# A change to a kernel

A Trainium2 kernel in raw Bass. Each change is traced through the code before it is run; then its result is given, and at the end why.

## The inputs

From the reference program:

~~~python
kernel_name = 'mk_sandwich_d1_jaxref_r8_9ef7e9'
~~~

The reference program's inputs, by name, type and shape:

~~~text
L0_attn_x: float32 [16, 512, 128]
L0_attn_w_qkv: float32 [384, 128]
L0_attn_b_qkv: float32 [384]
L0_attn_w_g1: float32 [8, 128]
L0_attn_b_g1: float32 [8]
L0_attn_w_g2: float32 [128, 8]
L0_attn_b_g2: float32 [128]
L0_attn_w_out: float32 [128, 128]
L0_attn_b_out: float32 [128]
L0_attn_ln_g: float32 [128]
L0_attn_ln_b: float32 [128]
L0_ffn_router_w: float32 [8, 128]
L0_ffn_rg: float32 [8, 128, 512]
L0_ffn_ru: float32 [8, 128, 512]
L0_ffn_rd: float32 [8, 512, 128]
L0_ffn_sg: float32 [128, 1024]
L0_ffn_su: float32 [128, 1024]
L0_ffn_sd: float32 [1024, 128]
~~~

## The kernel

This version passes the check below. Parts that the changes do not touch are left out, as marked.

~~~python
from contextlib import ExitStack
import concourse.bass as bass
from concourse import mybir
ALU = mybir.AluOpType
ACT = mybir.ActivationFunctionType
AX = mybir.AxisListType
F32 = mybir.dt.float32
F32R = mybir.dt.float32r
BF16 = mybir.dt.bfloat16
U32 = mybir.dt.uint32
ts = bass.ts
ds = bass.ds
P = 128
H = 128
LN_EPS = 1e-5
RMS_EPS = 1.1920929e-07
HEAD_DIM = 8
def build(nc, x, w_qkv_t, b_qkv, b_qkv_t, w_g1, b_g1, w_g2_t, b_g2, w_out_t, b_out, ln_g, ln_b,
          router_t, rg, ru, rd, sg, su, sd, out):
    B, N, _ = x.shape
    J = N // P
    E = rg.shape[0]
# ... lines 23 to 25 left out
    CS = IS // P
    CAP = max(int(1.25 * B * N / E), 1)
    SLOTS = E * CAP
    BLOCKS = [(a, min(N, CAP - a)) for a in range(0, CAP, N)]
    NBLK = len(BLOCKS)
    K = 2
    LAG = 3
# ... lines 33 to 35 left out
    with ExitStack() as ctx:
# ... lines 37 to 40 left out
        bank = [ctx.enter_context(nc.psum_tensor(f"bank{i}", [P, 512], F32)) for i in range(8)]
        passed = sem("passed")
        def alone(eng):
            eng.sem_inc(passed, 1)
        def need(eng, s, count):
            if not isinstance(count, int) or count > 0:
                eng.wait_ge(s, count)
        res = sb("res", [P, B * N])
        xf_hi = sb("xf_hi", [P, B * N], F32R)
        xf_lo = sb("xf_lo", [P, B * N], F32R)
        slots = sb("slots", [P, B * K * J], U32)
        wts = sb("wts", [P, B * K * J])
        ident = sb("ident", [P, P])
        mhalf = sb("mhalf", [P, 3 * J])
        shared = sb("shared", [P, B // 2 * N])
# ... lines 56 to 64 left out
        with ExitStack() as c1:
            def sb1(name, shape, dt=F32):
                return c1.enter_context(nc.sbuf_tensor("a_" + name, shape, dt))
# ... lines 68 to 71 left out
            wo_c = sb1("wo_c", [P, H])
# ... lines 73 to 80 left out
            lnb = sb1("lnb", [P, 1])
            bv_row = sb1("bv_row", [P, H])
# ... lines 83 to 89 stand in the diff
            head_mask = sb1("head_mask", [P, H])
            identb = sb1("identb", [P, P], BF16)
# ... lines 92 to 97 left out
            ve = sb1("ve", [P, 2 * J])
            rs = sb1("rs", [P, 2 * J])
# ... lines 100 to 103 left out
            q_t = sb1("q_t", [P, N])
            ek_t = sb1("ek_t", [P, N])
            ek = sb1("ek", [P, N])
# ... lines 107 to 111 left out
            a_t = sb1("a_t", [P, H])
            kv = sb1("kv", [P, H])
            kvh = sb1("kvh", [P, H])
            kv_sum = sb1("kv_sum", [P, 1])
            kvm = sb1("kvm", [P, H])
            squares = ek
            ssq_o = sb1("ssq_o", [P, J])
            ssq_y = sb1("ssq_y", [P, J])
            wide = sb1("wide", [P, 8 * N])
            s_raw = wide[:, 0:3 * IS]
            on, oa, u = (wide[:, k * N:(k + 1) * N] for k in range(3))
            xf = [wide[:, k * N:(k + 1) * N] for k in (3, 4)]
# ... lines 124 to 128 left out
            ve3 = sb1("ve3", [P, J])
            rs3 = sb1("rs3", [P, J])
            st4 = sb1("st4", [P, J * 6])
            mv4 = sb1("mv4", [P, J * 2])
# ... lines 133 to 147 left out
            placed = sb1("placed", [P, J * E])
            picked = sb1("picked", [P, K * J * E])
            slotf = sb1("slotf", [P, K * J])
            slot_now = [sb1(f"slot_now{q}", [P, K * J], U32) for q in range(2)]
            dl = sb1("dl", [P, J])
            dls = sb1("dls", [P, J])
            tw = sb1("tw", [P, J])
            h_hi = [sb1(f"h_hi{q}", [P, N], F32R) for q in range(RING)]
# ... lines 156 to 162 stand in the diff
                     "ve3 rs3 res st4 mv4 ve4 rs4 ms1 ms2 xf xfT_ps xf_hi xf_lo "
                     "lgt_ps lgt lg_ps lg top topi dl oh mask newly taken takenb rank_ps place "
# ... lines 165 to 171 left out
            FILLS = SLOTS * H // P // 1024 + 1
# ... lines 173 to 226 left out
            def _(g):
# ... lines 228 to 250 left out
                def power(dst, src, ready, done, n, width):
                    g.wait_ge(S[ready], n + 1)
                    g.tensor_tensor(dst[:, 0:width], src[:, 0:width], mhalf[:, 0:width], ALU.pow).then_inc(S[done], 1)
                def low(m, c):
                    g.wait_ge(S["hhi"], m * CS + c + 1)
                    need(g, S["down"], m * CS + c - RING + 1)
                    g.tensor_tensor(h_lo[c % RING][:, :], hid[c % 2], h_hi[c % RING][:, :].bitcast(F32),
                                    ALU.subtract).then_inc(S["hlo_odd"], 1)
                def scatter(q, cs):
                    for c in cs:
                        g.indirect_dma_start(
                            out=slot_x, out_offset=bass.IndirectOffsetOnAxis(ap=slot_now[q][:, c:c + 1], axis=0),
                            in_=tile_of(xf[q], c % J), in_offset=None,
# ... lines 264 to 294 stand in the diff
            def _(act):
# ... lines 296 to 301 stand in the diff
                    act.wait_ge(S[ready], n + 1)
                    for j in range(J):
                        o = nc.scalar.activation(tile_of(squares, j), tile_of(oy_ps, j), ACT.Square,
                                                 accum_out=ssq[:, j:j + 1])
                    o.then_inc(S[done], 1)
                def silu(m, c):
                    act.wait_ge(S["gate"], m * CS + c + 1)
                    need(act, S["hid"], m * CS + c)
                    nc.scalar.activation(gated, gate_ps[:, :], ACT.Silu).then_inc(S["silu"], 1)
                def high(m, c):
                    act.wait_ge(S["hid"], m * CS + c + 1)
                    need(act, S["down"], m * CS + c - RING + 1)
                    copy(h_hi[c % RING][:, :], hid[c % 2]).then_inc(S["hhi"], 1)
                def shared_out(m):
                    act.wait_ge(S["down"], m * CS + CS)
                    need(act, S["yr_ps"], m)
# ... lines 318 to 324 stand in the diff
                def turn_xn(b):
                    act.wait_ge(S["xnT_ps"], b + 1)
                    need(act, S["g_in"], b)
                    copy(xn_t[:, :], turn_ps[:, :]).then_inc(S["xnT"], 1)
                def step(h, i, q):
                    attend, project, route, share, ahead, routed = stages(i)
                    n, r, m, c = i - 1, i - 2, h - 1, 4 * q
                    later = not (isinstance(m, int) and m == 0)
# ... lines 333 to 336 left out
                    if project:
                        act.wait_ge(S["onT_ps"], n + 1)
                        nc.scalar.activation(oa, turn_ps[:, :], ACT.Identity, bias=lnb[:, 0:1],
# ... lines 340 to 346 stand in the diff
                        act.wait_ge(S["g_in"], i + 1)
                        nc.scalar.activation(tg[q][:, :], kg_ps[:, :], ACT.Tanh, bias=bg_half[:, 0:1],
# ... lines 349 to 354 stand in the diff
                    if attend:
                        act.wait_ge(S["q_in"], i + 1)
                        nc.scalar.activation(q_t[:, :], q_ps[:, :], ACT.Silu, bias=bqkv[:, 0:1],
# ... lines 358 to 388 stand in the diff
                steps(act.Fori, step)
                weight_tanh(B - 1)
# ... lines 391 to 393 left out
            def _(v):
                v.memset(zeros, 0.0).then_inc(S["zeros_ready"], 1)
                v.memset(onesb[:, :], 1.0).then_inc(S["setup_dve"], 1)
                v.memset(ones_row[:, :], 1.0).then_inc(S["setup_dve"], 1)
                v.memset(taken[:, :], 0.0).then_inc(S["setup_dve"], 1)
                v.memset(takenb[:, :], 0.0).then_inc(S["setup_dve"], 1)
                v.memset(ve[:, :], 1.0).then_inc(S["setup_dve"], 1)
                v.wait_ge(S["setup_act"], 2)
                v.tensor_tensor(wr_lo[:, :], wr[:, :], wr_hi[:, :].bitcast(F32), ALU.subtract).then_inc(S["setup_dve"], 1)
                v.reduce_sum(wo_sum[:, :], wo_half[:, :], AX.X).then_inc(S["wo_sums"], 1)
                v.reduce_sum(bo_sum[:, :], bo_row[:, :], AX.X).then_inc(S["wo_sums"], 1)
                v.wait_ge(S["wo_sums"], 2)
# ... lines 406 to 412 stand in the diff
                                ALU.mult).then_inc(S["bg_ready"], 1)
                def res_tile(b, j):
                    return res[:, ds(b * N + j * H, H)]
                def split_shared():
                    w = s_raw[:, 2 * IS:3 * IS].rearrange("p (c h) -> p c h", h=H)
                    v.wait_ge(S["s_in"], 48)
                    v.reduce_sum(sd_sum[:, :], w, AX.X).then_inc(S["sd_sums"], 1)
# ... lines 420 to 427 left out
                def hidden(m, c):
                    v.wait_ge(S["silu"], m * CS + c + 1)
                    v.wait_ge(S["up"], m * CS + c + 1)
                    need(v, S["hlo_odd" if c % 2 else "hlo_even"], m * (CS // 2) + c // 2)
                    v.tensor_tensor(hid[c % 2], gated, up_ps[:, :], ALU.mult).then_inc(S["hid"], 1)
                def low(m, c):
                    v.wait_ge(S["hhi"], m * CS + c + 1)
                    need(v, S["down"], m * CS + c - RING + 1)
                    v.tensor_tensor(h_lo[c % RING][:, :], hid[c % 2], h_hi[c % RING][:, :].bitcast(F32),
                                    ALU.subtract).then_inc(S["hlo_even"], 1)
# ... lines 438 to 463 left out
                def step(h, i, q):
# ... lines 465 to 494 left out
                    if attend:
                        v.wait_ge(S["aT_ps"], i + 1)
                        v.tensor_copy(a_t[:, :], small_ps[:, 0:H]).then_inc(S["aT"], 1)
                    if isinstance(i, int) and i == 2:
                        v.wait_ge(S["filled"], 16 * FILLS)
                    if share:
                        hidden(m, c)
                    if attend:
# ... lines 503 to 528 stand in the diff
                        for j in range(J):
                            o = v.max_index(topi[:, 8 * j:8 * j + 8], top[:, 8 * j:8 * j + 8], lg[:, E * j:E * j + E])
# ... lines 531 to 559 stand in the diff
                        v.tensor_tensor(place[:, :], kg_ps[:, 0:J * E], expert_base[:, :],
                                        ALU.add).then_inc(S["place"], 1)
                        v.wait_ge(S["newly"], r + 1)
                        v.tensor_tensor(taken[:, :], taken[:, :], newly[:, :], ALU.add).then_inc(S["taken"], 1)
                        v.wait_ge(S["place"], r + 1)
# ... lines 565 to 606 stand in the diff
                        v.wait_ge(S["ssq_o"], i + 1)
                        v.tensor_scalar(ve_o[:, :], ssq_o[:, :], 1.0 / H, LN_EPS, ALU.mult,
                                        ALU.add).then_inc(S["ve_o"], 1)
                    if project:
                        v.wait_ge(S["rs4"], n + 1)
                        need(v, scattered[1 - q], SCATTERS * (h - 1 + q))
                        need(v, S["xfT_ps"], n - 1)
                        for j in range(J):
# ... lines 615 to 631 stand in the diff
                normalise_x(0)
                steps(v.Fori, step)
                weights_of(B - 1)
            @block.tensor
            def _(pe):
                mm = nc.tensor.matmul
                def transposes(dst, src):
                    for j in range(J):
                        o = nc.tensor.transpose(dst[:, j * P:(j + 1) * P], src[:, j * P:(j + 1) * P], ident[:, :])
                    return o
# ... lines 642 to 645 left out
                def gate(m, c):
                    need(pe, S["silu"], m * CS + c)
                    product(gate_ps[:, :], c * P, xf_hi[:, ds(m * N, N)], xf_lo[:, ds(m * N, N)], True,
                            True).then_inc(S["gate"], 1)
                def up(m, c):
                    need(pe, S["hid"], m * CS + c)
                    product(up_ps[:, :], IS + c * P, xf_hi[:, ds(m * N, N)], xf_lo[:, ds(m * N, N)], True,
                            True).then_inc(S["up"], 1)
# ... lines 654 to 659 left out
                def down_behind(m, c):
                    if c >= LAG:
                        down(m, c - LAG)
                    elif not (isinstance(m, int) and m == 0):
# ... lines 664 to 673 stand in the diff
                    n, r, m, c = i - 1, i - 2, h - 1, 4 * q
                    later = not (isinstance(m, int) and m == 0)
                    if attend:
                        pe.wait_ge(S["xnT"], i + 1)
                        need(pe, S["tanh_g"], i)
                        need(pe, S["place"], r)
                        mm(kg_ps[:, :], wqkv[:, H:2 * H], xn_t[:, :], start=True, stop=True).then_inc(S["k_in"], 1)
                        need(pe, S["silu_q"], i)
                        mm(q_ps[:, :], wqkv[:, 0:H], xn_t[:, :], start=True, stop=True).then_inc(S["q_in"], 1)
# ... lines 683 to 706 stand in the diff
                        o.then_inc(S["aT_ps"], 1)
                    if route:
                        pe.wait_ge(S["xf_lo"], r + 1)
                        need(pe, S["tanh_g"], i + 1 if attend else B)
                        need(pe, S["place"], r)
                        hi, lo = xf_hi[:, ds(r * N, N)], xf_lo[:, ds(r * N, N)]
# ... lines 713 to 730 stand in the diff
                        for j in range(J):
                            o = nc.tensor.transpose(kg_ps[:, j * E:(j + 1) * E], lgt[:, j * P:(j + 1) * P],
# ... lines 733 to 741 stand in the diff
                        rank, chosen = je(kg_ps[:, 0:J * E]), je(mask[:, :])
                        mm(rank, onesb[:, :], takenb[:, :].rearrange("p (o e) -> p o e", o=1).broadcast_to([P, J, E]),
                           start=True, stop=False, skip_group_check=True)
                        for j in range(J):
                            o = mm(rank, before[:, :], chosen[:, j:j + 1, :].broadcast_to([P, J, E]), start=False,
                                   stop=(j == J - 1), skip_group_check=True)
                            if j < J - 1:
                                mm(rank[:, j + 1:J, :], identb[:, :],
                                   chosen[:, j:j + 1, :].broadcast_to([P, J - 1 - j, E]),
# ... lines 751 to 788 stand in the diff
                mm(small_ps[:, H:H + 1], g2[:, :], bg1[:, :], start=True, stop=True).then_inc(S["wg_psum"], 1)
                pe.wait_ge(S["ident"], 7)
                pe.wait_ge(S["wg_copied"], 1)
                pe.wait_ge(S["bg_ready"], 1)
# ... lines 793 to 799 stand in the diff
        with ExitStack() as c2:
            def sb2(name, shape, dt=F32):
# ... lines 802 to 1091 left out
        with ExitStack() as c3:
# ... lines 1093 to 1130 left out
            def _(act):
                def copy(dst, src):
                    return nc.scalar.activation(dst, src, ACT.Copy)
                def silu(g, c):
                    act.wait_ge(Q["t_gate"], g * CS + c + 1)
                    need(act, Q["t_hid"], g * CS + c - 1)
                    nc.scalar.activation(gated[c % 2][:, :], gate_ps[c % 2][:, :], ACT.Silu).then_inc(Q["t_silu"], 1)
                def high(g, c):
                    act.wait_ge(Q["t_hid"], g * CS + c + 1)
                    need(act, Q["t_down"], g * CS + c - RING + 1)
                    copy(h_hi[c % RING][:, :], hid[c % 2][:, :]).then_inc(Q["t_hhi"], 1)
# ... lines 1142 to 1151 left out
                def step(g, first):
                    for c in range(CS):
                        silu(g, c)
                        if c >= 1:
                            high(g, c - 1)
                        elif not first:
# ... lines 1158 to 1165 stand in the diff
                step(1, False)
                with act.Fori(2, HB) as g:
# ... lines 1168 to 1173 stand in the diff
                def gather(w, g, cs):
                    for c in cs:
# ... lines 1176 to 1203 stand in the diff
                    need(v, gathered[w], g * GATHERS)
                    v.tensor_copy(idx[w][:, :], slots[:, ds(batch[w](g) * K * J, K * J)]).then_inc(idx_set[w], 1)
                def hidden(g, c):
                    v.wait_ge(Q["t_silu"], g * CS + c + 1)
                    v.wait_ge(Q["t_up"], g * CS + c + 1)
# ... lines 1209 to 1211 left out
                def low(g, c):
                    v.wait_ge(Q["t_hhi"], g * CS + c + 1)
                    need(v, Q["t_down"], g * CS + c - RING + 1)
                    v.tensor_tensor(h_lo[c % RING][:, :], hid[c % 2][:, :], h_hi[c % RING][:, :].bitcast(F32),
                                    ALU.subtract).then_inc(Q["t_hlo"], 1)
# ... lines 1217 to 1235 left out
                def variance(w, g):
                    v.wait_ge(ssq_done[w], g + 1)
                    return v.tensor_scalar(ve[:, w * J:(w + 1) * J], ssq[w][:, :], 1.0 / H, LN_EPS, ALU.mult, ALU.add)
# ... lines 1239 to 1248 left out
                def step(g, first, second, last):
                    for c in range(CS):
                        hidden(g, c)
                        if c >= 1:
# ... lines 1253 to 1281 stand in the diff
                step(1, False, True, False)
                with v.Fori(2, HB - 1) as g:
# ... lines 1284 to 1291 stand in the diff
                final(FRESH, HB - 1, HB + 1)
            @block.tensor
            def _(pe):
                mm = nc.tensor.matmul
# ... lines 1296 to 1366 left out
~~~

## The check

Each version is built for the chip and then run in the instruction-level simulator with its race detector on. The run must end, and the outputs must be finite and agree with the reference within bounds. A version can fail by a data race, a semaphore race, a deadlock, NaN or inf, wrong values, a read of memory that it has not written, or a refusal by the build. The simulator fills memory that was never written with NaN and refuses most reads of bytes that still belong to an earlier tile.

## Change 1, to the kernel above

~~~diff
--- before.py
+++ after.py
@@ -83,7 +83,10 @@
             bo_row = sb1("bo_row", [1, H])
             bo_sum = sb1("bo_sum", [1, 1])
             bo_c = sb1("bo_c", [1, H])
+            bo_hi = sb1("bo_hi", [1, H], F32R)
+            bo_lo = sb1("bo_lo", [1, H], F32R)
             ones_row = sb1("ones_row", [1, P])
+            ones_r = sb1("ones_r", [1, P], F32R)
             wr = sb1("wr", [P, E])
             wr_hi = sb1("wr_hi", [P, E], F32R)
             wr_lo = sb1("wr_lo", [P, E], F32R)
@@ -156,7 +159,7 @@
             h_lo = [sb1(f"h_lo{q}", [P, N], F32R) for q in range(RING)]
             y_t = sb1("y_t", [P, N])
             turn_ps, kg_ps, q_ps, oy_ps, small_ps, gate_ps, up_ps, sy_ps = bank
-            names = ("consts ident weights zeros_ready filled setup_dve setup_act wg_psum wg_copied bg_ready wo_sums "
+            names = ("consts ident weights zeros_ready filled setup_dve setup_act wg_psum wg_copied bg_ready wo_sums bo_centred bo_hi "
                      "s_in sd_sums sd_centred s_hi_done s_lo_done "
                      "stats1 mv1 ve12 rs12 ve_o rs_o xn xnT_ps xnT q_in k_in g_in kmax kbias exp silu_q tanh_g "
                      "ekT_ps ek aT_ps aT kv_ps kvn kvh rksum kvm out_ps ssq_o on onT_ps oa u y_ps ssq_y "
@@ -264,31 +267,32 @@
                             bounds_check=SLOTS - 1, oob_is_err=False).then_inc(scattered[q], 16)
                 def step(h, i, q):
                     attend, project, route, share, ahead, routed = stages(i)
+                    if isinstance(i, int) and i == 3:
+                        g.wait_ge(S["filled"], 16 * FILLS)
                     if routed:
-                        scatter(1 - q, range(5, 8))
+                        g.wait_ge(S["slot_now"], i - 2)
+                        alone(g)
+                        scatter(1 - q, range(0, 5))
                     power(rs, ve, "ve12", "rs12", i + 1, 2 * J)
+                    if routed:
+                        scatter(1 - q, range(5, 7))
+                    if project:
+                        power(rs3, ve3, "ve3", "rs3", i - 1, J)
+                    if routed:
+                        scatter(1 - q, range(7, 8))
                     if share:
                         low(h - 1, 4 * q + 1)
                     if project:
-                        power(rs3, ve3, "ve3", "rs3", i - 1, J)
-                    if isinstance(i, int) and i == 2:
-                        g.wait_ge(S["filled"], 16 * FILLS)
-                    if route:
-                        g.wait_ge(S["slot_now"], i - 1)
-                        alone(g)
-                        scatter(q, range(0, 2))
-                    if project:
                         power(rs4, ve4, "ve4", "rs4", i - 1, J)
                     if attend:
                         power(rs_o, ve_o, "ve_o", "rs_o", i, J)
-                    if route:
-                        scatter(q, range(2, 5))
                     if share:
                         low(h - 1, 4 * q + 3)
                 g.wait_ge(S["ident"], 7)
                 power(rs, ve, "ve12", "rs12", 0, 2 * J)
                 steps(g.Fori, step)
-                scatter((B - 1) % 2, range(5, 8))
+                g.wait_ge(S["slot_now"], B)
+                scatter((B - 1) % 2, range(K * J))
                 for q in range(2):
                     g.wait_ge(scattered[q], SCATTERS * B // 2)
             @block.scalar
@@ -296,6 +300,9 @@
                 act.wait_ge(S["weights"], 12 * 16)
                 nc.scalar.activation(wr_hi[:, :], wr[:, :], ACT.Copy).then_inc(S["setup_act"], 1)
                 nc.scalar.mul(wo_half[:, :], wo[:, :], 0.5).then_inc(S["setup_act"], 1)
+                act.wait_ge(S["bo_centred"], 1)
+                nc.scalar.activation(bo_hi[:, :], bo_c[:, :], ACT.Copy).then_inc(S["bo_hi"], 1)
+                nc.scalar.activation(ones_r[:, :], ones_row[:, :], ACT.Copy).then_inc(S["bo_hi"], 1)
                 def copy(dst, src):
                     return nc.scalar.activation(dst, src, ACT.Copy)
                 def squares_of(ready, n, ssq, done):
@@ -318,7 +325,7 @@
                     copy(y_t[:, :], sy_ps[:, :]).then_inc(S["yt"], 1)
                 def shared_rows(m):
                     act.wait_ge(S["yr_ps"], m + 1)
-                    copy(shared[:, ds(m * N, N)], turn_ps[:, :]).then_inc(S["yr"], 1)
+                    copy(shared[:, ds(m * N, N)], small_ps[:, :]).then_inc(S["yr"], 1)
                 def weight_tanh(r):
                     act.wait_ge(S["dls"], r + 1)
                     nc.scalar.activation(tw[:, :], dls[:, :], ACT.Tanh, scale=0.5).then_inc(S["tanh_w"], 1)
@@ -340,7 +347,7 @@
                                              scale=lng[:, 0:1]).then_inc(S["oa"], 1)
                     if attend:
                         act.wait_ge(S["ekT_ps"], i + 1)
-                        copy(ek[:, :], turn_ps[:, :]).then_inc(S["ek"], 1)
+                        copy(ek[:, :], small_ps[:, :]).then_inc(S["ek"], 1)
                     if routed:
                         weight_tanh(r - 1)
                     if attend:
@@ -349,6 +356,8 @@
                                              scale=0.5).then_inc(S["tanh_g"], 1)
                     if share:
                         silu(m, c)
+                    if project:
+                        squares_of("y_ps", n, ssq_y, "ssq_y")
                     if route:
                         act.wait_ge(S["lgt_ps"], r + 1)
                         copy(lgt[:, :], kg_ps[0:E, :]).then_inc(S["lgt"], 1)
@@ -358,31 +367,28 @@
                                              scale=1.0).then_inc(S["silu_q"], 1)
                     if share:
                         high(m, c)
-                    if project:
-                        squares_of("y_ps", n, ssq_y, "ssq_y")
-                    if share:
                         silu(m, c + 1)
-                        high(m, c + 1)
-                        silu(m, c + 2)
                     if ahead:
                         turn_xn(i + 1)
                     if isinstance(i, int) and i == 0:
                         act.wait_ge(S["sd_centred"], 1)
                         copy(s_hi[:, :], s_raw).then_inc(S["s_hi_done"], 1)
                     if share:
-                        high(m, c + 2)
+                        high(m, c + 1)
+                    if attend:
+                        squares_of("out_ps", i, ssq_o, "ssq_o")
+                    if share:
+                        silu(m, c + 2)
                         if q == 0 and later:
                             shared_out(m - 1)
-                    if attend:
-                        squares_of("out_ps", i, ssq_o, "ssq_o")
-                    if share:
+                        high(m, c + 2)
+                    if project:
+                        act.wait_ge(S["xfT_ps"], n + 1)
+                        copy(xf_hi[:, ds(n * N, N)], turn_ps[:, :]).then_inc(S["xf_hi"], 1)
+                    if share:
+                        silu(m, c + 3)
                         if q == 0 and later:
                             shared_rows(m - 1)
-                        silu(m, c + 3)
-                    if project:
-                        act.wait_ge(S["xfT_ps"], n + 1)
-                        copy(xf_hi[:, ds(n * N, N)], turn_ps[:, :]).then_inc(S["xf_hi"], 1)
-                    if share:
                         high(m, c + 3)
                 act.wait_ge(S["bg_ready"], 1)
                 turn_xn(0)
@@ -406,7 +412,10 @@
                 v.scalar_tensor_tensor(out=wo_c[:, :], in0=wo_sum[:, 0:1].broadcast_to([P, H]), scalar=-1.0 / H,
                                        in1=wo_half[:, :], op0=ALU.mult, op1=ALU.add).then_inc(S["setup_dve"], 1)
                 v.scalar_tensor_tensor(out=bo_c[:, :], in0=bo_sum[:, 0:1].broadcast_to([1, H]), scalar=-1.0 / H,
-                                       in1=bo_row[:, :], op0=ALU.mult, op1=ALU.add).then_inc(S["setup_dve"], 1)
+                                       in1=bo_row[:, :], op0=ALU.mult, op1=ALU.add).then_inc(S["bo_centred"], 1)
+                v.wait_ge(S["bo_hi"], 2)
+                v.tensor_tensor(bo_lo[:, :], bo_c[:, :], bo_hi[:, :].bitcast(F32),
+                                ALU.subtract).then_inc(S["setup_dve"], 1)
                 v.wait_ge(S["wg_psum"], 1)
                 v.tensor_copy(wg[:, :], small_ps[:, 0:H]).then_inc(S["wg_copied"], 1)
                 v.tensor_scalar(bg_half[:, :], small_ps[:, H:H + 1], bg2[:, 0:1], 0.5, ALU.add,
@@ -503,26 +512,36 @@
                         v.wait_ge(S["kv_ps"], i + 1)
                         v.scalar_tensor_tensor(out=kv[:, :], in0=small_ps[:, 0:H], scalar=rksum[:, 0:1],
                                                in1=bv_row[:, :], op0=ALU.mult, op1=ALU.add).then_inc(S["kvn"], 1)
-                    if route:
-                        v.wait_ge(S["lg_ps"], r + 1)
-                        v.tensor_copy(lg[:, :], kg_ps[:, 0:J * E]).then_inc(S["lg"], 1)
-                    if attend:
                         v.wait_ge(S["kvn"], i + 1)
                         v.tensor_tensor_reduce(out=kvh[:, :], in0=kv[:, :], in1=head_mask[:, :], scale=1.0,
                                                scalar=0.0, op0=ALU.mult, op1=ALU.add,
                                                accum_out=kv_sum[:, 0:1]).then_inc(S["kvh"], 1)
-                    if route:
+                    if project:
+                        v.wait_ge(S["ssq_y"], n + 1)
+                        v.tensor_scalar(ve3[:, :], ssq_y[:, :], 1.0 / H, LN_EPS, ALU.mult,
+                                        ALU.add).then_inc(S["ve3"], 1)
+                    if attend:
+                        v.wait_ge(S["kvh"], i + 1)
+                        need(v, S["out_ps"], i)
+                        v.scalar_tensor_tensor(out=kvm[:, :], in0=kv_sum[:, 0:1].broadcast_to([P, H]),
+                                               scalar=-1.0 / H, in1=kvh[:, :], op0=ALU.mult,
+                                               op1=ALU.add).then_inc(S["kvm"], 1)
+                    if ahead:
+                        normalise_x(i + 1)
+                    if route:
+                        v.wait_ge(S["lg_ps"], r + 1)
+                        v.tensor_copy(lg[:, :], kg_ps[:, 0:J * E]).then_inc(S["lg"], 1)
                         v.wait_ge(S["lg"], r + 1)
                         alone(v)
                         for j in range(J):
                             o = v.max(top[:, 8 * j:8 * j + 8], lg[:, E * j:E * j + E])
                         o.then_inc(S["top"], 1)
-                    if attend:
-                        v.wait_ge(S["kvh"], i + 1)
-                        need(v, S["out_ps"], i)
-                        v.scalar_tensor_tensor(out=kvm[:, :], in0=kv_sum[:, 0:1].broadcast_to([P, H]),
-                                               scalar=-1.0 / H, in1=kvh[:, :], op0=ALU.mult,
-                                               op1=ALU.add).then_inc(S["kvm"], 1)
+                    if project:
+                        v.wait_ge(S["rs3"], n + 1)
+                        for j in range(J):
+                            o = v.scalar_tensor_tensor(out=res_tile(n, j), in0=tile_of(oy_ps, j), scalar=rs3[:, j:j + 1],
+                                                       in1=res_tile(n, j), op0=ALU.mult, op1=ALU.add)
+                        o.then_inc(S["res"], 1)
                     if route:
                         v.wait_ge(S["top"], r + 1)
                         alone(v)
@@ -531,29 +550,41 @@
                         o.then_inc(S["topi"], 1)
                         t3 = top[:, :].rearrange("p (j r) -> p j r", r=8)
                         v.tensor_tensor(dl[:, :], t3[:, :, 0], t3[:, :, 1], ALU.subtract).then_inc(S["dl"], 1)
+                    if project:
+                        v.wait_ge(S["res"], n + 1)
+                        alone(v)
+                        for j in range(J):
+                            o = v.bn_stats(st4[:, 6 * j:6 * j + 6], res_tile(n, j))
+                        o.then_inc(S["st4"], 1)
+                    if route:
                         v.wait_ge(S["topi"], r + 1)
                         i3 = topi[:, :].rearrange("p (j r) -> p j r", r=8)
                         for k in range(K):
                             o = v.tensor_tensor(je(oh[:, k * J * E:(k + 1) * J * E]), je(expert_id[:, :]),
                                                 i3[:, :, k:k + 1].broadcast_to([P, J, E]), ALU.is_equal)
                         o.then_inc(S["oh"], 1)
+                    if project:
+                        v.wait_ge(S["st4"], n + 1)
+                        alone(v)
+                        for j in range(J):
+                            o = v.bn_aggr(mv4[:, 2 * j:2 * j + 2], st4[:, 6 * j:6 * j + 6])
+                        o.then_inc(S["mv4"], 1)
+                    if route:
+                        v.wait_ge(S["oh"], r + 1)
+                        v.tensor_tensor(mask[:, :], oh[:, 0:J * E], oh[:, J * E:], ALU.add).then_inc(S["mask"], 1)
                         v.wait_ge(S["dl"], r + 1)
                         v.wait_ge(S["rs12"], i + 2)
                         v.tensor_tensor(dls[:, :], dl[:, :], rs[:, J:2 * J], ALU.mult).then_inc(S["dls"], 1)
-                        v.wait_ge(S["oh"], r + 1)
-                        v.tensor_tensor(mask[:, :], oh[:, 0:J * E], oh[:, J * E:], ALU.add).then_inc(S["mask"], 1)
-                    if share:
-                        low(m, c)
+                    if project:
+                        v.wait_ge(S["mv4"], n + 1)
+                        v.tensor_scalar(ve4[:, :], var_of(mv4), LN_EPS, None, ALU.add).then_inc(S["ve4"], 1)
                     if route:
                         v.wait_ge(S["mask"], r + 1)
                         v.tensor_reduce(newly[:, :], mask[:, :].rearrange("p (j e) -> p e j", e=E), AX.X,
                                         ALU.add).then_inc(S["newly"], 1)
                     if share:
                         hidden(m, c + 1)
-                    if project:
-                        v.wait_ge(S["ssq_y"], n + 1)
-                        v.tensor_scalar(ve3[:, :], ssq_y[:, :], 1.0 / H, LN_EPS, ALU.mult,
-                                        ALU.add).then_inc(S["ve3"], 1)
+                        low(m, c)
                     if route:
                         v.wait_ge(S["rank_ps"], r + 1)
                         v.tensor_scalar(fits[:, :], kg_ps[:, 0:J * E], float(CAP), None, ALU.is_lt)
@@ -565,42 +596,8 @@
                         v.tensor_tensor(placed[:, :], place[:, :], fits[:, :], ALU.mult).then_inc(S["placed"], 1)
                         v.wait_ge(S["taken"], r + 1)
                         v.tensor_copy(takenb[:, :], taken[:, :]).then_inc(S["takenb"], 1)
-                        v.wait_ge(S["placed"], r + 1)
-                        v.tensor_tensor(picked[:, :].rearrange("p (k c) -> p k c", k=K),
-                                        placed[:, :].rearrange("p (o c) -> p o c", o=1).broadcast_to([P, K, J * E]),
-                                        oh[:, :].rearrange("p (k c) -> p k c", k=K), ALU.mult).then_inc(S["picked"], 1)
-                        v.wait_ge(S["picked"], r + 1)
-                        v.tensor_reduce(slotf[:, :], picked[:, :].rearrange("p (c e) -> p c e", e=E), AX.X,
-                                        ALU.add).then_inc(S["slotf"], 1)
-                        v.wait_ge(S["slotf"], r + 1)
-                        v.tensor_scalar(slot_now[q][:, :], slotf[:, :], float(SLOTS), None,
-                                        ALU.add).then_inc(S["slot_now"], 1)
-                        v.tensor_scalar(slots[:, ds(r * K * J, K * J)], slotf[:, :], float(SLOTS), None,
-                                        ALU.add).then_inc(S["slots"], 1)
-                    if ahead:
-                        normalise_x(i + 1)
                     if share:
                         hidden(m, c + 2)
-                    if project:
-                        v.wait_ge(S["rs3"], n + 1)
-                        for j in range(J):
-                            o = v.scalar_tensor_tensor(out=res_tile(n, j), in0=tile_of(oy_ps, j), scalar=rs3[:, j:j + 1],
-                                                       in1=res_tile(n, j), op0=ALU.mult, op1=ALU.add)
-                        o.then_inc(S["res"], 1)
-                        v.wait_ge(S["res"], n + 1)
-                        alone(v)
-                        for j in range(J):
-                            o = v.bn_stats(st4[:, 6 * j:6 * j + 6], res_tile(n, j))
-                        o.then_inc(S["st4"], 1)
-                        v.wait_ge(S["st4"], n + 1)
-                        alone(v)
-                        for j in range(J):
-                            o = v.bn_aggr(mv4[:, 2 * j:2 * j + 2], st4[:, 6 * j:6 * j + 6])
-                        o.then_inc(S["mv4"], 1)
-                        v.wait_ge(S["mv4"], n + 1)
-                        v.tensor_scalar(ve4[:, :], var_of(mv4), LN_EPS, None, ALU.add).then_inc(S["ve4"], 1)
-                    if share:
-                        low(m, c + 2)
                     if isinstance(i, int) and i == 0:
                         split_shared()
                     if attend:
@@ -615,17 +612,34 @@
                             o = v.tensor_scalar(tile_of(xf[1 - q], j), res_tile(n, j), mean_of(mv4, j),
                                                 rs4[:, j:j + 1], ALU.subtract, ALU.mult)
                         o.then_inc(S["xf"], 1)
-                    if share:
-                        hidden(m, c + 3)
+                    if route:
+                        v.wait_ge(S["placed"], r + 1)
+                        v.tensor_tensor(picked[:, :].rearrange("p (k c) -> p k c", k=K),
+                                        placed[:, :].rearrange("p (o c) -> p o c", o=1).broadcast_to([P, K, J * E]),
+                                        oh[:, :].rearrange("p (k c) -> p k c", k=K), ALU.mult).then_inc(S["picked"], 1)
+                    if share:
+                        low(m, c + 2)
+                    if route:
+                        v.wait_ge(S["picked"], r + 1)
+                        v.tensor_reduce(slotf[:, :], picked[:, :].rearrange("p (c e) -> p c e", e=E), AX.X,
+                                        ALU.add).then_inc(S["slotf"], 1)
                     if attend:
                         v.wait_ge(S["rs_o"], i + 1)
                         need(v, S["onT_ps"], i)
                         v.tensor_tensor(jh(on), jh(oy_ps[:, :]), over_features(rs_o[:, :]),
                                         ALU.mult).then_inc(S["on"], 1)
+                    if route:
+                        v.wait_ge(S["slotf"], r + 1)
+                        v.tensor_scalar(slot_now[q][:, :], slotf[:, :], float(SLOTS), None,
+                                        ALU.add).then_inc(S["slot_now"], 1)
+                        v.tensor_scalar(slots[:, ds(r * K * J, K * J)], slotf[:, :], float(SLOTS), None,
+                                        ALU.add).then_inc(S["slots"], 1)
                     if project:
                         v.wait_ge(S["xf_hi"], n + 1)
                         v.tensor_tensor(xf_lo[:, ds(n * N, N)], turn_ps[:, :], xf_hi[:, ds(n * N, N)].bitcast(F32),
                                         ALU.subtract).then_inc(S["xf_lo"], 1)
+                    if share:
+                        hidden(m, c + 3)
                 v.wait_ge(S["ident"], 7)
                 stats_of_x(0, 0, 1)
                 moments_of_x(0).then_inc(S["ve12"], 1)
@@ -664,10 +678,11 @@
                         down(m - 1, CS + c - LAG)
                 def shared_rows(m):
                     pe.wait_ge(S["yt"], m + 1)
-                    transposes(turn_ps, y_t).then_inc(S["yr_ps"], 1)
+                    transposes(small_ps, y_t).then_inc(S["yr_ps"], 1)
                 def turn_xn(b):
                     pe.wait_ge(S["xn"], b + 1)
-                    need(pe, S["ek"], b)
+                    need(pe, S["oa"], b - 1)
+                    need(pe, S["xnT"], b)
                     transposes(turn_ps, xn).then_inc(S["xnT_ps"], 1)
                 def step(h, i, q):
                     attend, project, route, share, ahead, routed = stages(i)
@@ -683,24 +698,31 @@
                     if isinstance(i, int) and i == 2:
                         pe.wait_ge(S["s_lo_done"], 1)
                         pe.wait_ge(S["xf_lo"], 1)
-                    if share:
-                        gate(m, c)
-                        up(m, c)
                     if project:
                         pe.wait_ge(S["on"], n + 1)
                         need(pe, S["xf_lo"], n)
                         transposes(turn_ps, on).then_inc(S["onT_ps"], 1)
+                    if share:
+                        gate(m, c)
+                        up(m, c)
                     if attend:
                         pe.wait_ge(S["exp"], i + 1)
-                        if project:
-                            pe.wait_ge(S["oa"], n + 1)
-                        transposes(turn_ps, ek_t).then_inc(S["ekT_ps"], 1)
+                        need(pe, S["kvn"], i)
+                        if share and q == 1 and later:
+                            pe.wait_ge(S["yr"], m)
+                        transposes(small_ps, ek_t).then_inc(S["ekT_ps"], 1)
                         mm(kg_ps[:, :], wg[:, :], xn_t[:, :], start=True, stop=True).then_inc(S["g_in"], 1)
-                    if share:
-                        down_behind(m, c)
+                    if project:
+                        pe.wait_ge(S["u"], n + 1)
+                        for part in (bo_lo, bo_hi):
+                            mm(oy_ps[:, :], ones_r[:, :], part[:, :].rearrange("p (o h) -> p o h", o=1)
+                               .broadcast_to([1, J, H]), start=(part is bo_lo), stop=False, skip_group_check=True)
+                        for j in range(J):
+                            o = mm(tile_of(oy_ps, j), u[:, j * P:(j + 1) * P], wo_c[:, :],
+                                   start=False, stop=(j == J - 1), skip_group_check=True)
+                        o.then_inc(S["y_ps"], 1)
                     if attend:
                         pe.wait_ge(S["ek"], i + 1)
-                        need(pe, S["kvn"], i)
                         for j in range(J):
                             o = mm(small_ps[:, 0:H], tile_of(xn, j), tile_of(ek, j), start=(j == 0),
                                    stop=(j == J - 1))
@@ -713,18 +735,14 @@
                         mm(kg_ps[0:E, :], wr_lo[:, :], hi, start=True, stop=False)
                         mm(kg_ps[0:E, :], wr_hi[:, :], lo, start=False, stop=False)
                         mm(kg_ps[0:E, :], wr_hi[:, :], hi, start=False, stop=True).then_inc(S["lgt_ps"], 1)
-                    if project:
-                        pe.wait_ge(S["u"], n + 1)
-                        mm(oy_ps[:, :], ones_row[:, :], bo_c[:, :].rearrange("p (o h) -> p o h", o=1)
-                           .broadcast_to([1, J, H]), start=True, stop=False, skip_group_check=True)
-                        for j in range(J):
-                            o = mm(tile_of(oy_ps, j), u[:, j * P:(j + 1) * P], wo_c[:, :],
-                                   start=False, stop=(j == J - 1), skip_group_check=True)
-                        o.then_inc(S["y_ps"], 1)
                     if attend:
                         pe.wait_ge(S["aT"], i + 1)
                         mm(small_ps[:, 0:H], a_t[:, :], wqkv[:, 2 * H:3 * H], start=True, stop=True)\
                             .then_inc(S["kv_ps"], 1)
+                    if share:
+                        down_behind(m, c)
+                        gate(m, c + 1)
+                        up(m, c + 1)
                     if route:
                         pe.wait_ge(S["lgt"], r + 1)
                         alone(pe)
@@ -733,9 +751,19 @@
                                                     ident[0:E, 0:E])
                         o.then_inc(S["lg_ps"], 1)
                     if share:
-                        gate(m, c + 1)
-                        up(m, c + 1)
                         down_behind(m, c + 1)
+                    if ahead:
+                        turn_xn(i + 1)
+                    if attend:
+                        pe.wait_ge(S["kvm"], i + 1)
+                        pe.wait_ge(S["silu_q"], i + 1)
+                        if project:
+                            pe.wait_ge(S["res"], n + 1)
+                        for j in range(J):
+                            o = mm(tile_of(oy_ps, j), q_t[:, j * P:(j + 1) * P], kvm[:, :], start=True, stop=True)
+                        o.then_inc(S["out_ps"], 1)
+                    if share:
+                        gate(m, c + 2)
                     if route:
                         pe.wait_ge(S["mask"], r + 1)
                         need(pe, S["takenb"], r)
@@ -751,38 +779,20 @@
                                    start=False, stop=False, skip_group_check=True)
                         o.then_inc(S["rank_ps"], 1)
                     if share:
-                        gate(m, c + 2)
                         up(m, c + 2)
                         down_behind(m, c + 2)
-                    if ahead:
-                        turn_xn(i + 1)
-                    if share and q == 0 and later:
+                        gate(m, c + 3)
+                    if project:
+                        pe.wait_ge(S["xf"], n + 1)
+                        pe.wait_ge(S["oa"], n + 1)
                         if ahead:
                             pe.wait_ge(S["xnT"], i + 2)
-                        elif project:
-                            pe.wait_ge(S["oa"], n + 1)
-                        shared_rows(m - 1)
-                    if attend:
-                        pe.wait_ge(S["kvm"], i + 1)
-                        pe.wait_ge(S["silu_q"], i + 1)
-                        if project:
-                            pe.wait_ge(S["res"], n + 1)
-                        for j in range(J):
-                            o = mm(tile_of(oy_ps, j), q_t[:, j * P:(j + 1) * P], kvm[:, :], start=True, stop=True)
-                        o.then_inc(S["out_ps"], 1)
-                    if share:
-                        gate(m, c + 3)
+                        transposes(turn_ps, xf[1 - q]).then_inc(S["xfT_ps"], 1)
+                    if share:
+                        if q == 0 and later:
+                            need(pe, S["kvn"], i + 1 if attend else B)
+                            shared_rows(m - 1)
                         up(m, c + 3)
-                    if project:
-                        pe.wait_ge(S["xf"], n + 1)
-                        if ahead:
-                            pe.wait_ge(S["xnT"], i + 2)
-                        elif attend:
-                            pe.wait_ge(S["ek"], i + 1)
-                        if share and q == 0 and later:
-                            pe.wait_ge(S["yr"], m)
-                        transposes(turn_ps, xf[1 - q]).then_inc(S["xfT_ps"], 1)
-                    if share:
                         down_behind(m, c + 3)
                 pe.wait_ge(S["weights"], 12 * 16)
                 mm(small_ps[:, 0:H], g1[:, :], g2[:, :], start=True, stop=True)
@@ -793,7 +803,6 @@
                 pe.wait_ge(S["setup_dve"], 8)
                 turn_xn(0)
                 steps(pe.Fori, step)
-                pe.wait_ge(S["xf_lo"], B)
                 for c in range(CS - LAG, CS):
                     down(SHARED_1 - 1, c)
                 shared_rows(SHARED_1 - 1)
@@ -1158,8 +1167,8 @@
                             high(g - 1, CS - 1)
                         if c == LAG and not first:
                             y_copy(g - 1)
-                        if c == LAG:
-                            squares_of(KEPT, g)
+                        if c == 1 and not first:
+                            squares_of(KEPT, g - 1)
                         if c == CS - 2 and not first:
                             squares_of(FRESH, g - 1)
                 step(0, True)
@@ -1168,6 +1177,7 @@
                     step(g, False)
                 high(HB - 1, CS - 1)
                 y_copy(HB - 1)
+                squares_of(KEPT, HB - 1)
                 squares_of(FRESH, HB - 1)
             @block.gpsimd
             def _(gp):
@@ -1176,28 +1186,24 @@
                         gp.indirect_dma_start(out=tile_of(routed[w][c // J], c % J), out_offset=None, in_=slot_y,
                                               in_offset=bass.IndirectOffsetOnAxis(ap=idx[w][:, c:c + 1], axis=0),
                                               bounds_check=SLOTS, oob_is_err=False).then_inc(gathered[w], 16)
-                def step(g, first, last):
-                    if not last:
-                        gp.wait_ge(idx_set[KEPT], g + 2)
-                        gp.wait_ge(z_done[KEPT], g + 1)
+                def powers(n):
+                    gp.wait_ge(Q["t_ve"], n)
+                    gp.tensor_tensor(rs[:, :], ve[:, :], mhalf[:, 0:2 * J], ALU.pow).then_inc(Q["t_rs"], 1)
+                def step(g, first):
+                    for w in range(2):
+                        gp.wait_ge(idx_set[w], g + 1)
+                        if not first:
+                            gp.wait_ge(z_done[w], g)
                         alone(gp)
-                        gather(KEPT, g + 1, range(K * J))
-                    gp.wait_ge(idx_set[FRESH], g + 1)
-                    if not first:
-                        gp.wait_ge(z_done[FRESH], g)
-                    alone(gp)
-                    gather(FRESH, g, range(0, J))
-                    gp.wait_ge(Q["t_ve"], g + 1)
-                    gp.tensor_tensor(rs[:, :], ve[:, :], mhalf[:, 0:2 * J], ALU.pow).then_inc(Q["t_rs"], 1)
-                    gather(FRESH, g, range(J, 2 * J))
-                gp.wait_ge(idx_set[KEPT], 1)
-                gather(KEPT, 0, range(K * J))
-                step(0, True, False)
-                with gp.Fori(1, HB - 1) as g:
-                    step(g, False, False)
-                step(HB - 1, False, True)
-                gp.wait_ge(Q["t_ve"], HB + 1)
-                gp.tensor_tensor(rs[:, :], ve[:, :], mhalf[:, 0:2 * J], ALU.pow).then_inc(Q["t_rs"], 1)
+                        gather(w, g, range(0, 2))
+                        if w == KEPT and not first:
+                            powers(g)
+                        gather(w, g, range(2, K * J))
+                step(0, True)
+                with gp.Fori(1, HB) as g:
+                    step(g, False)
+                powers(HB)
+                powers(HB + 1)
             @block.vector
             def _(v):
                 def index(w, g):
@@ -1253,29 +1259,29 @@
                             low(g, c - 1)
                         elif not first:
                             low(g - 1, CS - 1)
-                        if c == 0:
-                            if not first:
-                                final(KEPT, g - 1, g)
-                            if not first and not second:
+                        if c == 0 and first:
+                            index(FRESH, g)
+                        if c == 1 and not first:
+                            o = variance(KEPT, g - 1)
+                            if not second:
+                                o = variance(FRESH, g - 2)
+                            o.then_inc(Q["t_ve"], 1)
+                        if c == 2 and not first:
+                            index(FRESH, g)
+                        if c == 3 and not first:
+                            final(KEPT, g - 1, g)
+                            if not second:
                                 final(FRESH, g - 2, g)
-                            if first:
-                                index(FRESH, g)
-                        if c == 1:
+                        if c == 4 and not first:
+                            mix_first(FRESH, g - 1)
+                        if c == 5 and not first:
+                            mix_second(FRESH, g - 1)
+                        if c == CS - 2:
                             mix_first(KEPT, g)
                             if not last:
                                 index(KEPT, g + 1)
-                        if c == 2:
+                        if c == CS - 1:
                             mix_second(KEPT, g)
-                        if c == 4 and not first:
-                            index(FRESH, g)
-                            mix_first(FRESH, g - 1)
-                        if c == 5 and not first:
-                            mix_second(FRESH, g - 1)
-                        if c == CS - 1:
-                            o = variance(KEPT, g)
-                            if not first:
-                                o = variance(FRESH, g - 1)
-                            o.then_inc(Q["t_ve"], 1)
                 index(KEPT, 0)
                 v.memset(ve[:, :], 1.0).then_inc(Q["t_ones"], 1)
                 step(0, True, False, False)
@@ -1284,8 +1290,10 @@
                     step(g, False, False, False)
                 step(HB - 1, False, False, True)
                 low(HB - 1, CS - 1)
+                variance(KEPT, HB - 1)
+                variance(FRESH, HB - 2).then_inc(Q["t_ve"], 1)
+                final(FRESH, HB - 2, HB)
                 final(KEPT, HB - 1, HB)
-                final(FRESH, HB - 2, HB)
                 mix_first(FRESH, HB - 1)
                 mix_second(FRESH, HB - 1)
                 variance(FRESH, HB - 1).then_inc(Q["t_ve"], 1)
~~~

### Trace

1. The hunks in order.
 - Setup buffers: `bo_hi`, `bo_lo` [1, H] and `ones_r` [1, P], all F32R.
 - Semaphores: `bo_centred`, `bo_hi`.
 - GpSimd step: the scatters of a batch move whole into the next step, and the powers are reordered.
 - ACT setup: two copies, to `bo_hi` and `ones_r`.
 - ACT: `shared_rows` and the `ek` copy read `small_ps` instead of `turn_ps`.
 - ACT step: `squares_of("y_ps", ...)` moves up; silu, high, out_ps squares and xf_hi are reordered.
 - DVE setup: `bo_c` signals `bo_centred`; `bo_lo` takes its `setup_dve` increment.
 - DVE step: kvm, ve3, normalise_x, res, st4, mv4, ve4, picked, slotf, slot_now and hidden move.
 - PE: `shared_rows` goes to `small_ps`; `turn_xn` has new waits; ekT goes to `small_ps`; the y product moves before aT with F32R bias matmuls; out_ps, rank, xfT and turn_xn move; the final `xf_lo` wait goes.
 - Last part (c3): KEPT squares, gathers, powers, variance, index, mix and final are rescheduled.

2. Setup counts. `setup_dve` gets 5 memsets, `wr_lo` (6), `wo_c` (7) and now `bo_lo` (8); PE still waits `setup_dve` 8. ACT waits `bo_centred` 1, writes `bo_hi` and `ones_r`, and raises `bo_hi` to 2. DVE then waits `v.wait_ge(S["bo_hi"], 2)` before reading `bo_hi`. The `ones_row` memset precedes `bo_centred` on DVE, with the `setup_act` and `wo_sums` waits between. PE reads all three buffers after 8. No cycle arises, since ACT's part needs only `weights` and `bo_centred`.

3. New operands. `ones_r` [1, P] as stationary operand and a [1, J, H] broadcast as moving operand are SBUF reads by TensorE, with output the one bank `oy_ps`. The bo_lo matmul has `start=True` over the whole bank and the others `start=False`, so the later tiles add. The growth is 512 bytes for each buffer, 1.5 KiB; the total cannot be formed from what is printed.

4. Scatters. Steps run as i = 2h + q. At i = 3, q = 1, `g.wait_ge(S["slot_now"], 1)` matches batch 0, and `scatter(0, ...)` uses `slot_now[0]` and `xf[0]`, batch 0's parity. DVE's rewrite of `xf[1 - q]` needs `scattered[0]` at SCATTERS * (1 - 1 + 1), one batch. All eight scatters precede the rs4 power on the queue, so DVE's wait on `rs4` and then on the scatters does not close a cycle. The `filled` wait moves to i = 3, the first step that scatters.

5. `small_ps`. Is an earlier reader overrun? ekT waits `need(pe, S["kvn"], i)`, and in q = 1 steps also `yr` at m, the count that the preceding q = 0 step's row copy brings. The aT product waits `ek` i + 1, so ACT's read of `small_ps` is over. kv waits `aT`; shared_rows waits `kvn`. The final `shared_rows` waits `yt`, raised by an ACT copy that is issued behind the previous row copy, and the Trainium skill calls ScalarE's queue strict FIFO. The bank is kept apart.

6. `turn_ps`. At i = 1, k_in waits `xnT` 2, so onT does not overrun the xn transpose. `turn_xn(2)` waits `oa` 1, batch 0's read of onT. xfT waits `oa` and, if ahead, `xnT` 3. The next onT waits `xf_lo`. Closed by those four waits.

7. The moved y product: can PE reach it? It waits `u`. No printed line after `aT` in the DVE step writes `u`, nor does the GpSimd step, so its writer lies among left-out lines; its position relative to aT on DVE can be placed before it only by that exclusion. ACT's `oa`, `ek` and `tanh_g` all come before the y squares and depend on PE work issued before y. No cycle shows.

8. What does moving y change for ACT? `squares_of` writes its elementwise result: `nc.scalar.activation(tile_of(squares, j), tile_of(oy_ps, j), ACT.Square, accum_out=...)`. The setup says `squares = ek`. So each squares pass overwrites the `ek` buffer. Who still reads `ek` then? PE's `mm(small_ps[:, 0:H], tile_of(xn, j), tile_of(ek, j), ...)`, the aT product.

9. Old order: PE issued aT, then the logits, then y. The skill says that matmuls start and complete in program order, so ACT's wait on `y_ps` n + 1 also meant that aT had finished reading `ek`. The alias was safe by that order.

10. New order, run at i = 1 (attend and project true, route and share false, n = 0).
 - PE: onT, ekT into `small_ps`, g_in, then `pe.wait_ge(S["u"], 1)`, the bias matmuls and four y matmuls raising `y_ps` to 1, and only then `pe.wait_ge(S["ek"], 2)` and the four aT matmuls reading `ek`.
 - ACT: `copy(ek, small_ps)` raises `ek` to 2, then tanh_g, then `squares_of("y_ps", 0, ...)`, which waits `y_ps` 1 and writes `ek[:, 0:H]` onward.
 - When `y_ps` reaches 1, PE goes on to aT and ACT goes on to the squares. Both touch the same 4 × 128 columns of `ek`.

11. Does some other wait order them? ACT's lines between the `ek` copy and the squares are weight_tanh (waits `dls`), tanh_g (waits `g_in`) and silu (waits `gate`, `hid`); none needs `aT_ps`. `squares_of` waits only its `ready` semaphore. PE's aT waits only `ek`, which is the copy, earlier than the squares. Neither direction is ordered: the squares may land before aT reads, during it or after. At a middle step, i = 4, the added silu(m, c) needs `gate(m, c)`, which PE issues before ekT, so it does not help. The suspicion stands. The out_ps squares stay safe: out_ps waits `kvm`, which follows `kv_ps` and so aT.

12. Other places. `normalise_x(i + 1)` stands after DVE's `kv_ps` wait, so the aT reads of `xn` are over. res waits `rs3`, whose power precedes the odd `low` on GpSimd; out_ps waits `res` before reusing `oy_ps`. hidden(c + 3) follows xf_lo on DVE, while ACT issues silu(c + 3) after xf_hi and PE issues up(c + 3) after xfT, with no cycle. In the last part, `powers(g)` waits `t_ve` g, raised at c = 1 of trip g after the KEPT squares of g - 1, issued by ACT at c = 1; the counts reach HB and HB + 1 at the end.

13. Weighing. The setup, the scatters and the bank changes trace clean. The fault met first is at i = 1: ACT's y squares, written through the alias `squares = ek`, against PE's aT reads of `ek`, with no wait between them in either direction. The lack of order holds on every schedule, and both start on about the same event. Wrong sums would be a further result, but the race detector should report the unordered pair first. The forecast is a data race on `ek`.

Verdict before the run: it fails with a data race (chance of passing: 4 in 100).

### Result

The version failed with a data race.

~~~text
RaceCondition: Single-core race (core 0)
WRITE(a_ek) without proper synchronization with prior op READ(a_ek) which is PE instruction #44, but this WRITE is only synchronized with PE instructions through #43.
Prior Instruction I-2463 :  PE Matmult wait:S[ek]>=2 out=[dt.float32@bank4_set:[[512, 128], [1, 128]]] in=[dt.float32@a_ek_set:[[512, 128], [1, 128]], dt.float32@a_xn_set:[[512, 128], [1, 128]]] start_tensor_calc=True stop_tensor_calc=False tile_size=(128, 128) tile_position=(0, 0) 
Current Instruction I-539 : ACT Activation wait:S[y_ps]>=1 out=[dt.float32@a_ek_set:[[512, 128], [1, 128]], dt.float32@a_ssq_y_set:[[4, 128], [1, 1]]] in=[dt.float32@bank3_set:[[512, 128], [1, 128]], 0, 1, 0] func=ActivationFunctionType.Square 
~~~

## Why change 1 failed

Another version passed the same check. Against the failing version:

~~~diff
--- before.py
+++ after.py
@@ -117,7 +117,6 @@
             kvh = sb1("kvh", [P, H])
             kv_sum = sb1("kv_sum", [P, 1])
             kvm = sb1("kvm", [P, H])
-            squares = ek
             ssq_o = sb1("ssq_o", [P, J])
             ssq_y = sb1("ssq_y", [P, J])
             wide = sb1("wide", [P, 8 * N])
@@ -305,10 +304,10 @@
                 nc.scalar.activation(ones_r[:, :], ones_row[:, :], ACT.Copy).then_inc(S["bo_hi"], 1)
                 def copy(dst, src):
                     return nc.scalar.activation(dst, src, ACT.Copy)
-                def squares_of(ready, n, ssq, done):
+                def squares_of(ready, n, ssq, done, scratch):
                     act.wait_ge(S[ready], n + 1)
                     for j in range(J):
-                        o = nc.scalar.activation(tile_of(squares, j), tile_of(oy_ps, j), ACT.Square,
+                        o = nc.scalar.activation(tile_of(scratch, j), tile_of(oy_ps, j), ACT.Square,
                                                  accum_out=ssq[:, j:j + 1])
                     o.then_inc(S[done], 1)
                 def silu(m, c):
@@ -357,7 +356,7 @@
                     if share:
                         silu(m, c)
                     if project:
-                        squares_of("y_ps", n, ssq_y, "ssq_y")
+                        squares_of("y_ps", n, ssq_y, "ssq_y", ek_t)
                     if route:
                         act.wait_ge(S["lgt_ps"], r + 1)
                         copy(lgt[:, :], kg_ps[0:E, :]).then_inc(S["lgt"], 1)
@@ -376,7 +375,7 @@
                     if share:
                         high(m, c + 1)
                     if attend:
-                        squares_of("out_ps", i, ssq_o, "ssq_o")
+                        squares_of("out_ps", i, ssq_o, "ssq_o", ek)
                     if share:
                         silu(m, c + 2)
                         if q == 0 and later:
~~~

`squares = ek` makes every Square pass write its elementwise result into `ek`. The change moves PE's y product in front of the aT product, which reads `tile_of(ek, j)`. PE therefore issues the matmul that raises `y_ps` before it issues aT. At i = 1, ACT's `squares_of("y_ps", n, ssq_y, "ssq_y")` waits only `y_ps` >= 1, while PE's aT waits only `ek` >= 2, raised by the earlier ACT copy. Nothing orders the two. The message names this pair: a PE Matmult waiting `S[ek]>=2` that reads `a_ek` and `a_xn` into bank4, and an ACT Square waiting `S[y_ps]>=1` that writes `a_ek`, synchronized with PE only through #43.

In the kernel before the change aT was issued before y. The Trainium skill says matmuls start and complete in program order, so `y_ps` also covered aT's reads.

The repair drops the alias and passes `ek_t` to the y squares. PE's transposes of `ek_t` stand before the y product, so `y_ps` now covers the only reader of that buffer that is printed. The out_ps squares keep `ek`, covered through `kvm`, which follows `kv_ps` and aT. This cures the race.

A chip could be harmed: the skill calls engines independent processors and unsynchronized access to the same memory a real hazard, so aT could read squares in place of `ek` (not run).

The trace in hindsight. The forecast was right, by the true cause. Steps 8 to 11 decided it: the alias, the old order, the new order, and the absence of a wait either way; the message shows the same pair and the same values, `ek` 2 and `y_ps` 1. Step 7 rested on left-out lines for the writer of `u`; the repaired version's pass settles that no deadlock lies there in the simulator. That pass also supports steps 2 to 6 and 12, whose lines the repair leaves alone, and the unsummed space in step 3. Step 11's account of the out_ps squares stands, since the passing version still gives them `ek`.

To carry over. When a producer that signals a semaphore is moved ahead of another instruction on its queue, check what else that signal covered, including scratch outputs written under an alias such as `squares = ek`.
